# A change to a kernel

A Trainium2 kernel in raw Bass. Each change is traced through the code before it is run; then its result is given, and at the end why.

## The inputs

From the reference program:

~~~python
kernel_name = 'mk_decoder_preln_d2_seqx_r8_ee9d0e'
~~~

The reference program's inputs, by name, type and shape:

~~~text
x: float32 [2, 512, 128]
ctx_1024: float32 [2, 154, 128]
mask_BxSxS2_bk1: bool [2, 512, 154]
L0_attn_w_qkv: float32 [384, 128]
L0_attn_w_proj: float32 [128, 128]
L0_attn_q_norm_w: float32 [8]
L0_attn_k_norm_w: float32 [8]
L0_xattn_Wq: float32 [128, 1024]
L0_xattn_Wk: float32 [128, 1024]
L0_xattn_Wv: float32 [128, 1024]
L0_xattn_Wo: float32 [1024, 128]
L0_xattn_bo: float32 [128]
L0_ffn_ln1_w: float32 [128]
L0_ffn_c_attn_w: float32 [128, 384]
L0_ffn_c_proj_w: float32 [128, 128]
L0_ffn_ln2_w: float32 [128]
L0_ffn_router_w: float32 [128, 8]
L0_ffn_w1: float32 [128, 2048]
L0_ffn_w2: float32 [2048, 128]
L1_xattn_Wq: float32 [128, 128]
L1_xattn_bq: float32 [128]
L1_xattn_Wk: float32 [128, 128]
L1_xattn_bk: float32 [128]
L1_xattn_Wv: float32 [128, 128]
L1_xattn_bv: float32 [128]
L1_ffn_rw1: float32 [128, 128]
L1_ffn_rb1: float32 [128]
L1_ffn_rw2: float32 [128, 8]
L1_ffn_rb2: float32 [8]
L1_ffn_we1: float32 [8, 128, 512]
L1_ffn_be1: float32 [8, 512]
L1_ffn_we2: float32 [8, 512, 128]
L1_ffn_be2: float32 [8, 128]
~~~

## The kernel

This version passes the check below. Parts that the changes do not touch are left out, as marked.

~~~python
from contextlib import ExitStack
import concourse.bass as bass
from concourse import mybir
P = 128
NB = 2
# ... lines 6 to 11 stand in the diff
XD = 64
XC = H * XD // P
NP = H // 2
TERM = 6
SLOT = 64
E = 8
F0 = 256 // P
F1 = 512 // P
# ... lines 20 to 23 left out
X_SCALE = XD ** -0.5
# ... lines 25 to 32 left out
PT_AT = [0, TOK, 2 * TOK, TOK + 384]
C_ID, C_CAUSAL, C_CAUSALT, C_COS, C_SIN, C_TRI, C_END = 0, 128, 640, 768, 800, 832, 896
def decoder(nc, a, out):
    with ExitStack() as ctx:
        def sb(name, shape, dt=FP):
            return ctx.enter_context(nc.sbuf_tensor(name, shape, dt))
# ... lines 39 to 43 left out
        bank = [ctx.enter_context(nc.psum_tensor(f"bank{i}", [P, 512], FP)) for i in range(8)]
        con = sb("con", [P, C_END])
        ident = con[:, C_ID:C_ID + P]
        ident_bf = sb("ident_bf", [P, P], BF)
        causal = con[:, C_CAUSAL:C_CAUSAL + TOK]
# ... lines 49 to 55 left out
        early = sb("early", [P, 4, H * XD])
        wq_x, wk_x, wv_x = early[:, 0, :], early[:, 1, :], early[:, 2, :]
        wo_x = early[:, 3, :].rearrange("p (c n) -> p c n", c=XC)
        ctxT = sb("ctxT", [P, NB * CTX])
        mask8 = sb("mask8", [P, NB * NT, CTX], U8)
        mask = sb("mask", [P, NB * NT, CTX])
# ... lines 62 to 64 left out
        cols = sb("cols", [P, 3 + E * F1])
        bq, bk, rb1, be1 = cols[:, 0:1], cols[:, 1:2], cols[:, 2:3], cols[:, 3:3 + E * F1]
        wq_l1 = sb("wq_l1", [P, 3, P])
        router = sb("router", [P, E])
# ... lines 69 to 79 stand in the diff
        zT = sb("zT", [P, NB, TOK])
        ln_stats = sb("ln_stats", [P, NT, 6])
        ln_mv = sb("ln_mv", [P, NT, 2])
# ... lines 83 to 87 left out
        qk = sb("qk", [P, 2, NT * H, HD])
        rest = sb("rest", [P, 2, NT * H, HD])
        sq, rope_b = rest, rest
        rms_v = sb("rms_v", [P, 2 * NT * H])
        rms_l = sb("rms_l", [P, 2 * NT * H])
        rms_0 = sb("rms_0", [P, 2 * NT * H])
        rms_t = sb("rms_t", [P, 2 * NT * H])
        rope_c = sb("rope_c", [P, 2, NT, HD])
# ... lines 96 to 121 stand in the diff
        g_e = sb("g_e", [P, NT, E])
        g_cmp = sb("g_cmp", [P, NT * E, E])
        g_eq = sb("g_eq", [P, NT * E, E])
        g_rank = sb("g_rank", [P, NT * E])
        g_sum = sb("g_sum", [P, NT])
        gate = sb("gate", [P, NB, NT, E])
        gateT = sb("gateT", [E, TOK])
# ... lines 129 to 143 left out
        k1T = sb("k1T", [P, NB, CTX])
# ... lines 145 to 192 left out
        pre_full, pre_done = sem("pre_full"), sem("pre_done")
        block = ctx.enter_context(nc.Block())
        @block.sync
        def _(sp):
            for group, dst, src in loads:
                if group == "moe1":
                    sp.wait_ge(x_added, 4)
                sp.dma_start(dst, src).then_inc(sem(f"load_{group}"), 16)
            out_v = out.rearrange("b (t p) c -> p (b t) c", p=P)
            for b in range(NB):
                sp.wait_ge(x_added, 12 + b + 1)
                sp.dma_start(out_v[:, tiles(b), :], x[:, tiles(b), :]).then_inc(x_stored, 16)
            sp.wait_ge(x_stored, 16 * NB)
        @block.tensor
        def _(pe):
            mm, tr = nc.tensor.matmul, nc.tensor.transpose
            def context():
                i = 0
                def start():
                    if i >= 4:
                        pe.wait_ge(pre_done, i - 3)
                    return bank[i % 4]
                loaded(pe, "ctx")
                loaded(pe, "wk_x")
                for b in range(NB):
                    for c in range(XC):
                        o = start()
                        mm(o[:, 0:CTX], wk_x[:, c * P:c * P + P], ctxT[:, b * CTX:b * CTX + CTX],
                           start=True, stop=True).then_inc(pre_full, 1)
# ... lines 222 to 234 stand in the diff
                    mm(o[:, 0:CTX], wq_l1[:, 1, :], ctxT[:, b * CTX:b * CTX + CTX],
                       start=True, stop=True).then_inc(pre_full, 1)
                    i += 1
                    for h in range(2):
                        o = start()
                        at = b * CTX + h * HC
                        mm(o[0:HC, 0:P], ctxT[:, at:at + HC], wq_l1[:, 2, :],
                           start=True, stop=True).then_inc(pre_full, 1)
                        i += 1
            def transpose_z(s, b):
                pe.wait_ge(z_ready, 2 * s + b + 1)
                for t in range(NT):
                    last = tr(bank[0][:, t * P:t * P + P], z[:, NT * b + t, :], ident)
                last.then_inc(zT_full, 1)
                pe.wait_ge(zT_ready, zt_index(s, b) + 1)
            def causal_attention(s, b):
# ... lines 251 to 260 left out
                pe.wait_ge(S("qk_copied"), 2 * (b + 1))
                def to_qkT(u):
# ... lines 263 to 268 left out
                    for i, src in enumerate((qs, ks)):
                        for t in range(NT):
                            at = t * H + 2 * u
# ... lines 272 to 274 left out
                def raw_scores(u, some):
                    g = NP * b + u
                    pe.wait_ge(S("qkT_ready"), g + 1)
                    for i in some:
# ... lines 279 to 281 left out
                        hh, t = i % 2, i // 2
# ... lines 283 to 286 left out
                def to_qmT(u):
                    g = NP * b + u
                    pe.wait_ge(S("max_ready"), g + 1)
                    if g:
                        pe.wait_ge(S("qmT_ready"), g)
                    o = bank[0][:].bitcast(BF)
                    for t in range(NT):
                        at = t * H + 2 * u
                        last = tr(o[:, t * P:t * P + P],
                                  qs[:, at:at + 2, :].rearrange("p h c -> p (h c)"), ident_bf[:])
                    last.then_inc(S("qmT_full"), 1)
                def scores(u, c):
                    g = NP * b + u
                    m = 6 * g + c
                    if m >= 3:
                        pe.wait_ge(S("pT_ready"), m - 2)
                    o = bank[4 + m % 3]
                    r = slice(SLOT * (c // 3), SLOT * (c // 3) + SLOT)
                    for j, at in CHUNKS[c % 3]:
                        q0, w = j, (NT - j) * P
                        mm(o[:, at:at + w], qkT[r, g % 2, TOK + j * P:TOK + j * P + P],
                           qmT[r, g % 2, q0 * P:TOK], start=True, stop=False)
                        last = mm(o[:, at:at + P], ident_bf[:], causalT_bf[:], start=False, stop=True)
# ... lines 310 to 344 stand in the diff
                loaded(pe, "proj0" if s == 0 else "att2")
                pe.wait_ge(S("oT_ready"), b + 1)
                for t in range(NT):
                    last = mm(bank[7][:, t * P:t * P + P], oT[:, t * P:t * P + P], w_proj[n][:],
                              start=True, stop=True)
                last.then_inc(S("proj_full"), 1)
            def cross_attention(b):
# ... lines 352 to 355 left out
                for c in range(XC):
                    n = XC * b + c
                    if c >= 2:
                        pe.wait_ge(S("q_ready"), n - 1)
                    mm(bank[c % 2][:], wq_x[:, c * P:c * P + P], zT[:, b, :], start=True, stop=True)\
                        .then_inc(S("q_full"), 1)
                pe.wait_ge(S("q_ready"), XC * (b + 1))
                def scores(i):
                    g = XC * NT * b + i
                    c, t = i // NT, i % NT
                    if g >= 2:
                        pe.wait_ge(S("max_done"), g - 1)
                    for hh in range(2):
                        r = slice(XD * hh, XD * hh + XD)
                        last = mm(bank[2 * (g % 2) + hh][:, 0:CTX], qTx[r, c, t * P:t * P + P],
                                  kTx[r, b, c, :], start=True, stop=True)
# ... lines 372 to 414 stand in the diff
                    for c in range(XC):
                        last = mm(bank[7][:, t * P:t * P + P], oxT[:, c, t * P:t * P + P], wo_x[:, c, :],
                                  start=(c == 0), stop=(c == XC - 1))
                last.then_inc(S("proj_full"), 1)
            def experts(s, b):
                n, fc = (0, F0) if s == 3 else (1, F1)
# ... lines 421 to 423 left out
                if s == 3:
                    loaded(pe, "router")
                    for t in range(NT):
                        last = mm(bank[1][:, t * E:t * E + E], zT[:, b, t * P:t * P + P], router[:],
                                  start=True, stop=True)
                else:
                    loaded(pe, "l1r")
                    mm(bank[2][:], rw1[:], zT[:, b, :], start=True, stop=True).then_inc(S("r_full"), 1)
                    pe.wait_ge(S("r_ready"), b + 1)
                    for t in range(NT):
                        last = mm(bank[1][:, t * E:t * E + E], rT[:, t * P:t * P + P], rw2[:],
# ... lines 435 to 471 left out
            def divergence_attention(b):
                S = lambda name: sem(f"d_{name}")
                pe.wait_ge(x_added, 8 + b)
                pe.wait_ge(S("p_ready"), NT * (b + 1))
# ... lines 476 to 499 left out
                last.then_inc(S("o_full"), 1)
            def cross_attention_1(b):
# ... lines 502 to 504 left out
                mm(bank[1][:], wq_l1[:, 0, :], zT[:, b, :], start=True, stop=True).then_inc(S("q_full"), 1)
# ... lines 506 to 510 left out
                for t in range(NT):
                    pe.wait_ge(S("p_ready"), NT * b + t + 1)
# ... lines 513 to 516 left out
                    if t % 2:
                        last.then_inc(S("pT_full"), 1)
                pe.wait_ge(S("pT_ready"), 2 * (b + 1))
# ... lines 520 to 524 left out
                last.then_inc(S("o_full"), 1)
# ... lines 526 to 528 left out
            for b in range(NB):
                if b == 0:
                    pe.wait_ge(pre_done, PRE)
                causal_attention(0, b)
            for b in range(NB):
                cross_attention(b)
            for b in range(NB):
                causal_attention(2, b)
            for b in range(NB):
                experts(3, b)
            for b in range(NB):
                divergence_attention(b)
            for b in range(NB):
                cross_attention_1(b)
            for b in range(NB):
                experts(6, b)
        @block.scalar
        def _(act):
            af = nc.scalar.activation
            own = sem("act_own")
            own_n = [0]
            def link(ins):
                own_n[0] += 1
# ... lines 552 to 557 stand in the diff
                link(af(ln_log[:], ln_var[:], ACT.Ln))
                af(ln_r0[:], ln_log[:], ACT.Exp, scale=-0.5).then_inc(log_out, 1)
            def copy_zT(s, b):
                act.wait_ge(zT_full, zt_index(s, b) + 1)
                nc.scalar.copy(zT[:, b, :], bank[0][:]).then_inc(zT_ready, 1)
            def context():
                i = 0
                for b in range(NB):
                    for c in range(XC):
                        i += 1
                        act.wait_ge(pre_full, i)
# ... lines 569 to 581 stand in the diff
                    act.wait_ge(pre_full, i)
                    af(k1T[:, b, :], bank[(i - 1) % 4][:, 0:CTX], ACT.Identity, bias=bk).then_inc(pre_done, 1)
                    for h in range(2):
                        i += 1
                        act.wait_ge(pre_full, i)
                        nc.scalar.copy(v1[:, b, h, :], bank[(i - 1) % 4][0:HC, 0:P]).then_inc(pre_done, 1)
            def causal_attention(s, b):
                S = lambda name: sem(f"a{s}_{name}")
                copy_zT(s, b)
                for t in range(2):
                    act.wait_ge(S("qkv_full"), NT * b + t + 1)
                    rows_t = slice(t * H, t * H + H)
# ... lines 594 to 600 stand in the diff
                    af(rms_0[:], rms_l[:], ACT.Exp, scale=-0.5).then_inc(S("rms_out"), 1)
                act.wait_ge(S("qk_ready"), b + 1)
                n = NT * H
                def parts(i, dst, at, times):
                    src = (qk[:, i] if at == 0 else rest[:, i]).unsqueeze(2).to_broadcast([P, n, times, HD])
                    return nc.scalar.copy(dst[:, :, at:at + times * HD].rearrange("p n (r d) -> p n r d", r=times), src)
# ... lines 607 to 611 left out
                def copy_qkT(u):
                    g = NP * b + u
                    act.wait_ge(S("qkT_full"), g + 1)
                    nc.scalar.copy(qkT[:, g % 2, :], bank[1][:].bitcast(BF)).then_inc(S("qkT_ready"), 1)
                def copy_qmT(u):
                    g = NP * b + u
# ... lines 618 to 637 stand in the diff
                S = lambda name: sem(f"x_{name}")
                copy_zT(1, b)
                for c in range(XC):
                    act.wait_ge(S("q_full"), XC * b + c + 1)
                    nc.scalar.copy(qTx[:, c, :], bank[c % 2][:]).then_inc(S("q_ready"), 1)
                n = XC * NT
# ... lines 644 to 669 stand in the diff
                copy_zT(s, b)
                if s == 6:
                    act.wait_ge(S("r_full"), b + 1)
                    af(rT[:], bank[2][:], ACT.Silu, bias=rb1).then_inc(S("r_ready"), 1)
                act.wait_ge(S("gate_in"), b + 1)
                af(g_e[:], logit[:], ACT.Exp).then_inc(S("gate_out"), 1)
                for e in range(E):
                    for c in range(fc):
# ... lines 678 to 681 left out
                        f = e * fc + c
                        if s == 3:
                            ins = af(hT[:, m % 8, :], bank[2 + m % 4][:], ACT.Gelu)
# ... lines 685 to 690 stand in the diff
            def divergence_attention(b):
                S = lambda name: sem(f"d_{name}")
                act.wait_ge(S("max_ready"), b + 1)
                for t in range(NT):
                    ins = af(a_e[:, t, :], z[:, NT * b + t, :], ACT.Exp, bias=a_max[:, t:t + 1],
                             accum_out=a_sum[:, t:t + 1])
                link(ins)
                af(a_log[:], a_sum[:], ACT.Ln).then_inc(S("log_ready"), 1)
# ... lines 699 to 701 left out
                for t in range(NT):
                    af(a_p[:, t, :], z[:, NT * b + t, :], ACT.Exp, bias=a_nb[:, t:t + 1])\
                        .then_inc(S("p_ready"), 1)
                act.wait_ge(S("t_full"), 2 * b + 1)
                nc.scalar.copy(a_pT, bank[0][:]).then_inc(S("t_ready"), 1)
                act.wait_ge(S("t_full"), 2 * b + 2)
                nc.scalar.copy(a_lpT, bank[1][:]).then_inc(S("t_ready"), 1)
                act.wait_ge(S("ent_ready"), b + 1)
                for t in range(NT):
                    act.wait_ge(S("s_full"), NT * b + t + 1)
                    af(b_p[:, t, :], bank[2 + t][:], ACT.Exp, bias=a_nent[:, t:t + 1],
                       accum_out=b_sum[:, t:t + 1]).then_inc(S("e_ready"), 1)
                for t in range(NT):
                    act.wait_ge(S("eT_full"), NT * b + t + 1)
                    nc.scalar.copy(b_pT[:, t, :], bank[t % 2][:]).then_inc(S("eT_ready"), 1)
            def cross_attention_1(b):
# ... lines 718 to 720 left out
                af(oT[:, :], bank[1][:], ACT.Identity, bias=bq).then_inc(S("q_ready"), 1)
                act.wait_ge(S("neg_ready"), b + 1)
                for t in range(NT):
                    af(b_p[:, t, 0:CTX], bank[2 + t // 2][:, t % 2 * CTX:t % 2 * CTX + CTX], ACT.Exp,
                       bias=c_neg[:, t:t + 1], scale=L1X_SCALE, accum_out=b_sum[:, t:t + 1])\
                        .then_inc(S("p_ready"), 1)
# ... lines 727 to 732 stand in the diff
            stages = [lambda b: causal_attention(0, b), cross_attention, lambda b: causal_attention(2, b),
                      lambda b: experts(3, b), divergence_attention, cross_attention_1, lambda b: experts(6, b)]
            for s, stage in enumerate(stages):
                for b in range(NB):
# ... lines 737 to 742 left out
        def _(dve):
            v = nc.vector
            own = sem("dve_own")
            own_n = [0]
            def link(ins):
                own_n[0] += 1
                ins.then_inc(own, 1)
                dve.wait_ge(own, own_n[0])
            norms = [0]
            def inverse_root(r, r0, var, tmp):
                link(v.tensor_tensor(tmp, r0, r0, ALU.mult))
                link(v.tensor_tensor(tmp, tmp, var, ALU.mult))
                link(v.tensor_scalar(tmp, tmp, -0.5, 1.5, ALU.mult, ALU.add))
                link(v.tensor_tensor(r, r0, tmp, ALU.mult))
            def layer_norm(b, src, dst, weight=None, done=None):
                norms[0] += 1
                for t in range(NT):
                    ins = v.bn_stats(ln_stats[:, t, :], src[:, NT * b + t, :])
                link(ins)
                for t in range(NT):
                    ins = v.bn_aggr(ln_mv[:, t, :], ln_stats[:, t, :])
# ... lines 764 to 768 left out
                for t in range(NT):
                    ins = v.tensor_scalar(dst[:, NT * b + t, :], src[:, NT * b + t, :], ln_mv[:, t, 0:1],
                                          ln_r[:, t:t + 1], ALU.subtract, ALU.mult)
                if weight is not None:
                    link(ins)
                    d = dst[:, tiles(b), :]
                    ins = v.tensor_tensor(d, d, weight.unsqueeze(1).to_broadcast([P, NT, P]), ALU.mult)
                if done is None:
                    link(ins)
                else:
                    ins.then_inc(done, 1)
# ... lines 780 to 786 left out
                else:
                    layer_norm(b, x, z, done=z_ready)
            def make_constants():
# ... lines 790 to 797 stand in the diff
                loaded(dve, "qk_w")
                link(v.tensor_scalar(qk_w[:, 0, :], qk_w[:, 0, :], SELF_SCALE, None, ALU.mult))
                half = HD // 2
                for i in range(2):
                    v.tensor_tensor(rope_c[:, i], cos, qk_w[:, i, :].unsqueeze(1).to_broadcast([P, NT, HD]),
                                    ALU.mult)
                    for h in range(2):
                        link(v.tensor_tensor(
                            rope_s[:, i, :, half * h:half * h + half], sin[:, :, half * h:half * h + half],
                            qk_w[:, i, half - half * h:HD - half * h].unsqueeze(1).to_broadcast([P, NT, half]),
                            ALU.mult))
            def causal_attention(s, b):
                S = lambda name: sem(f"a{s}_{name}")
                for t in range(2, NT):
                    dve.wait_ge(S("qkv_full"), NT * b + t + 1)
                    rows_t = slice(t * H, t * H + H)
                    src = bank[1 + t][:, 0:3 * P].rearrange("p (j h d) -> p j h d", j=3, h=H)
# ... lines 815 to 821 stand in the diff
                n = NT * H
                both = qk[:].rearrange("p i n d -> p (i n) d")
                link(v.memset(qs[:, :, TERM * HD:TERM * HD + 2], 0.0))
                if s == 0:
                    link(v.tensor_tensor(sq[:].rearrange("p i n d -> p (i n) d"), both, both, ALU.mult))
                    link(v.tensor_reduce(rms_v[:], sq[:].rearrange("p i n d -> p (i n) d"), AX, ALU.add))
                    v.tensor_scalar(rms_v[:], rms_v[:], 1.0 / HD, EPS_RMS, ALU.mult, ALU.add)\
# ... lines 829 to 832 left out
                    link(v.tensor_tensor(both, both, rms_l[:].unsqueeze(2).to_broadcast([P, 2 * n, HD]), ALU.mult))
                    half = HD // 2
                    for i in range(2):
                        for h in range(2):
                            sh = slice(half * h, half * h + half)
                            so = slice(half - half * h, HD - half * h)
                            link(v.tensor_tensor(
                                rope_b[:, i, :, sh].rearrange("p (t h) d -> p t h d", t=NT),
                                qk[:, i, :, so].rearrange("p (t h) d -> p t h d", t=NT),
                                rope_s[:, i, :, sh].unsqueeze(2).to_broadcast([P, NT, H, half]), ALU.mult))
                        q_i = qk[:, i].rearrange("p (t h) d -> p t h d", t=NT)
                        link(v.tensor_tensor(q_i, q_i, rope_c[:, i].unsqueeze(2).to_broadcast([P, NT, H, HD]),
# ... lines 845 to 858 left out
                def maxima(u):
                    g = NP * b + u
                    for i in range(8):
# ... lines 862 to 864 left out
                        hh, t = i % 2, i // 2
                        w = (t + 1) * P
                        v.tensor_tensor_reduce(s_scr[:, i % 4, 0:w], bank[2 + hh][:, 0:w], causal[:, TOK - w:TOK], 1.0,
                                               LOWEST, ALU.add, ALU.max, top[:, g % 2, t, hh:hh + 1])\
                            .then_inc(S("max_done"), 1)
                    dve.wait_ge(S("max_done"), 8 * (g + 1))
                    q_t = qs.rearrange("p (t h) c -> p t h c", t=NT)[:, :, 2 * u:2 * u + 2, :]
                    link(v.tensor_scalar(q_t[:, :, :, TERM * HD], top[:, g % 2], -1.0, None, ALU.mult))
# ... lines 873 to 891 stand in the diff
                                bank[7][:].rearrange("p (t c) -> p t c", t=NT), ALU.add).then_inc(x_added, 1)
                dve.wait_ge(x_added, 2 * s + b + 1)
            def cross_attention(b):
                S = lambda name: sem(f"x_{name}")
# ... lines 896 to 901 stand in the diff
                    t = i % NT
                    dve.wait_ge(S("s_full"), g + 1)
                    if g >= 2:
                        dve.wait_ge(S("p_ready"), g - 1)
                    for hh in range(2):
                        ins = v.tensor_tensor_reduce(xs[:, g % 2, hh, :], bank[2 * (g % 2) + hh][:, 0:CTX],
                                                     mask[:, NT * b + t, :], 1.0, LOWEST, ALU.add, ALU.max,
                                                     xtop[:, g % 2, hh:hh + 1])
                    ins.then_inc(S("max_done"), 1)
# ... lines 911 to 930 stand in the diff
                dve.wait_ge(S("proj_full"), b + 1)
                v.tensor_tensor(xb, xb, bank[7][:].rearrange("p (t c) -> p t c", t=NT), ALU.add)\
                    .then_inc(x_added, 1)
                dve.wait_ge(x_added, 2 + b + 1)
            def experts(s, b):
                S = lambda name: sem(f"m{s}_{name}")
                dve.wait_ge(S("logit_full"), b + 1)
                src = bank[1][:, 0:NT * E].rearrange("p (t e) -> p t e", t=NT)
                if s == 3:
                    link(v.tensor_copy(logit[:], src))
                else:
                    loaded(dve, "l1r")
                    link(v.tensor_tensor(logit[:], src, rb2[:].unsqueeze(1).to_broadcast([P, NT, E]), ALU.add))
                link(v.tensor_reduce(g_max[:], logit[:], AX, ALU.max))
                v.tensor_tensor(logit[:], logit[:], g_max[:].unsqueeze(2).to_broadcast([P, NT, E]), ALU.subtract)\
# ... lines 946 to 948 left out
                if s == 3:
                    link(v.tensor_reduce(g_sum[:], g_e[:], AX, ALU.add))
                    link(v.reciprocal(g_sum[:], g_sum[:]))
                    link(v.tensor_tensor(g_e[:], g_e[:], g_sum[:].unsqueeze(2).to_broadcast([P, NT, E]), ALU.mult))
# ... lines 953 to 955 left out
                for t in range(NT):
# ... lines 957 to 961 left out
                    ins = v.tensor_tensor(ge, ge, tri, ALU.mult)
# ... lines 963 to 973 left out
                for e in range(E):
                    g = E * b + e
                    dve.wait_ge(S("e_full"), g + 1)
                    for t in range(NT):
                        dst = total[:, NT * b + t, :]
                        ins = v.scalar_tensor_tensor(dst, bank[6 + g % 2][:, t * P:t * P + P], gate[:, b, t, e:e + 1],
                                                     dst, ALU.mult, ALU.add)
                    ins.then_inc(S("e_done"), 1)
# ... lines 982 to 988 left out
            def divergence_attention(b):
# ... lines 990 to 1002 left out
                dve.wait_ge(S("p_ready"), NT * (b + 1))
                for t in range(NT):
                    ins = v.tensor_tensor_reduce(a_scr[:, t, :], a_p[:, t, :], a_lp[:, t, :], 1.0, 0.0, ALU.mult,
                                                 ALU.add, a_ent[:, t:t + 1])
                link(ins)
                v.tensor_scalar(a_nent[:], a_ent[:], -1.0, None, ALU.mult).then_inc(S("ent_ready"), 1)
                dve.wait_ge(S("e_ready"), NT * (b + 1))
                link(v.reciprocal(b_rs[:], b_sum[:]))
                dve.wait_ge(S("o_full"), b + 1)
                for t in range(NT):
                    xt = x[:, NT * b + t, :]
                    ins = v.scalar_tensor_tensor(xt, bank[7][:, t * P:t * P + P], b_rs[:, t:t + 1], xt,
                                                 ALU.mult, ALU.add)
                ins.then_inc(x_added, 1)
                dve.wait_ge(x_added, 8 + b + 1)
            def cross_attention_1(b):
# ... lines 1019 to 1024 left out
                for i in range(2):
                    ins = v.tensor_reduce(c_max[:, 2 * i:2 * i + 2],
                                          bank[2 + i][:, 0:2 * CTX].rearrange("p (t k) -> p t k", t=2), AX, ALU.max)
                link(ins)
                v.tensor_scalar(c_neg[:], c_max[:], -L1X_SCALE, None, ALU.mult).then_inc(S("neg_ready"), 1)
                dve.wait_ge(S("p_ready"), NT * (b + 1))
                link(v.reciprocal(b_rs[:], b_sum[:]))
                dve.wait_ge(S("o_full"), b + 1)
                for t in range(NT):
                    xt = x[:, NT * b + t, :]
                    ins = v.scalar_tensor_tensor(xt, bank[7][:, t * P:t * P + P], b_rs[:, t:t + 1], xt,
                                                 ALU.mult, ALU.add)
                ins.then_inc(x_added, 1)
                dve.wait_ge(x_added, 10 + b + 1)
            loaded(dve, "x")
            for b in range(NB):
                next_input(0, b)
            make_constants()
            dve.wait_ge(pre_done, PRE)
            stages = [lambda b: causal_attention(0, b), cross_attention, lambda b: causal_attention(2, b),
                      lambda b: experts(3, b), divergence_attention, cross_attention_1, lambda b: experts(6, b)]
            for s, stage in enumerate(stages):
                for b in range(NB):
# ... lines 1048 to 1054 stand in the diff
    import numpy as np
    import concourse.bacc as bacc
    from concourse.bass_utils import run_bass_kernel_spmd
# ... lines 1058 to 1062 left out
    con[:, C_CAUSAL + TOK - P:C_CAUSAL + TOK] = np.where(r[None, :] <= r[:, None], 0.0, -3.0e38)
    con[:, C_CAUSALT:C_CAUSALT + P] = np.where(r[:, None] <= r[None, :], 0.0, -3.0e38)
    freqs = np.float32(32.0) ** (-np.arange(0, HD, 2, dtype=np.float32) / np.float32(HD))
    ang = np.arange(TOK, dtype=np.float32)[:, None] * freqs[None, :].astype(np.float32)
# ... lines 1067 to 1072 left out
    cols = np.concatenate([arr("L1_xattn_bq").reshape(1, P), arr("L1_xattn_bk").reshape(1, P),
                           arr("L1_ffn_rb1").reshape(1, P), arr("L1_ffn_be1").reshape(E * F1, P)]).T
    ins = {
# ... lines 1076 to 1099 left out
~~~

## The check

Each version is built for the chip and then run in the instruction-level simulator with its race detector on. The run must end, and the outputs must be finite and agree with the reference within bounds. A version can fail by a data race, a semaphore race, a deadlock, NaN or inf, wrong values, a read of memory that it has not written, or a refusal by the build. The simulator fills memory that was never written with NaN and refuses most reads of bytes that still belong to an earlier tile.

## Change 1, to the kernel above

~~~diff
--- before.py
+++ after.py
@@ -6,6 +6,8 @@
 NT = 4
 TOK = NT * P
 CTX = 154
+REM = CTX - P
+RP = 32
 HC = CTX // 2
 H = 16
 HD = 8
@@ -69,11 +71,12 @@
         rw1 = sb("rw1", [P, P])
         rw2 = sb("rw2", [P, E])
         be2 = sb("be2", [E, P])
-        values_x = sb("values_x", [P, NB * 2 * H * (XD + 1)])
-        vx = values_x[0:HC, :].rearrange("p (b h n d) -> p b h n d", b=NB, h=2, n=H)
+        values_x = sb("values_x", [P, 2 * NB * H * XD])
+        vx = values_x[:, 0:NB * H * XD].rearrange("p (b n d) -> p b n d", b=NB, n=H)
+        vr = values_x[0:2 * RP, NB * H * XD:].rearrange("p (b c n) -> p b c n", b=NB, c=XC)
         w1 = [sb("w1_l0", [P, E * F0 * P]), early[:].rearrange("p a n -> p (a n)")]
         w2 = [sb("w2_l0", [P, E * F0, P]),
-              values_x[:, 0:E * F1 * P].rearrange("p (c n) -> p c n", n=P)]
+              values_x[:].rearrange("p (c n) -> p c n", n=P)]
         x = sb("x", [P, NB * NT, P])
         y = sb("y", [P, NB * NT, P])
         z = sb("z", [P, NB * NT, P])
@@ -96,26 +99,29 @@
         rope_s = sb("rope_s", [P, 2, NT, HD])
         slots = sb("slots", [P, 2, NT * H * SLOT], BF)
         qs, ks = (slots[:, i, :].rearrange("p (n c) -> p n c", c=SLOT) for i in range(2))
-        v9 = sb("v9", [P, NB, NT, H, HD + 1])
+        v9 = sb("v9", [P, NT, H, 32])
+        o_quad = sb("o_quad", [P, TOK])
         qkT = sb("qkT", [P, 2, 2 * TOK], BF)
         qmT = sb("qmT", [P, 2, TOK], BF)
         s_scr = sb("s_scr", [P, 4, TOK])
         top = sb("top", [P, 2, NT, 2])
         pT = sb("pT", [P, 2, 2, 5 * TOK // 2])
-        rsum = sb("rsum", [P, NT, 2])
+        rsum = sb("rsum", [P, NT, 4])
         o_tok = sb("o_tok", [P, NT, P])
         oT = sb("oT", [P, TOK])
         kTx = sb("kTx", [P, NB, XC, CTX])
         wide = sb("wide", [P, 8, TOK])
         qTx = oxT = hT = wide
-        xs = sb("xs", [P, 2, 2, CTX])
         xtop = sb("xtop", [P, 2, 2])
         xneg = sb("xneg", [P, 2, 2])
-        xp = sb("xp", [P, 2, 2, CTX])
-        xpT = sb("xpT", [HC, 2, 4 * P])
-        xrs = sb("xrs", [P, 2, 2])
-        ox = pT[:].rearrange("p a h n -> p (a h n)")[:, 0:NT * XC * P].rearrange(
-            "p (t c n) -> p t c n", t=NT, c=XC)
+        xsum = sb("xsum", [P, 3, 2])
+        xrs = sb("xrs", [P, 3, 2])
+        flat = pT[:].rearrange("p a h n -> p (a h n)")
+        xpT = flat[:, 0:4 * TOK].rearrange("p (a h q) -> p a h q", a=2, h=2)
+        xrT = flat[0:2 * RP, 4 * TOK:6 * TOK].rearrange("p (a q) -> p a q", a=2)
+        xp = flat[:, 6 * TOK:6 * TOK + 6 * CTX].rearrange("p (a h k) -> p a h k", a=3, h=2)
+        xq = flat[:, 9 * TOK:9 * TOK + 6 * RP].rearrange("p (a h k) -> p a h k", a=3, h=2)
+        xs = flat[:, 8 * TOK:8 * TOK + 4 * CTX].rearrange("p (a h k) -> p a h k", a=2, h=2)
         rT = sb("rT", [P, TOK])
         logit = sb("logit", [P, NT, E])
         g_max = sb("g_max", [P, NT])
@@ -222,13 +228,19 @@
                         i += 1
                 loaded(pe, "wv_x")
                 for b in range(NB):
+                    at = b * CTX
+                    for w in range(2):
+                        o = start()
+                        mm(o[:], ctxT[:, at:at + P], wv_x[:, 512 * w:512 * w + 512],
+                           start=True, stop=True).then_inc(pre_full, 1)
+                        i += 1
+                    o = start()
+                    by_head = wv_x.rearrange("p (c h d) -> p c h d", h=2, d=XD)
                     for h in range(2):
-                        for w in range(2):
-                            o = start()
-                            at = b * CTX + h * HC
-                            mm(o[0:HC, :], ctxT[:, at:at + HC], wv_x[:, 512 * w:512 * w + 512],
-                               start=True, stop=True).then_inc(pre_full, 1)
-                            i += 1
+                        last = mm(o[RP * h:RP * h + REM, :], ctxT[:, at + P:at + CTX], by_head[:, :, h, :],
+                                  start=True, stop=True)
+                    last.then_inc(pre_full, 1)
+                    i += 1
                 loaded(pe, "l1kv")
                 for b in range(NB):
                     o = start()
@@ -310,35 +322,45 @@
                     last.then_inc(S("scores_full"), 1)
                 def values(u, hh):
                     g = NP * b + u
-                    if hh == 0 and g:
-                        pe.wait_ge(S("o_done"), g)
+                    if u % 2 == 0 and hh == 0 and g:
+                        pe.wait_ge(S("o_done"), g // 2)
                     pe.wait_ge(S("pT_ready"), 6 * g + 3 * (hh + 1))
+                    quarter = 32 * (2 * (u % 2) + hh)
+                    for j in range(NT):
+                        w = (NT - j) * P
+                        last = mm(bank[7][quarter:quarter + 32, j * P:TOK], v9[:, j, 2 * u + hh, :],
+                                  pT[:, g % 2, hh, PT_AT[j]:PT_AT[j] + w], start=(j == 0), stop=(j == NT - 1))
+                    last.then_inc(S("o_full"), 1)
+                def turn_outputs(u):
+                    pe.wait_ge(S("quad_ready"), (NP * b + u + 1) // 2)
                     for t in range(NT):
-                        at = (2 * t + hh) * (HD + 1)
-                        for j in range(t + 1):
-                            col = PT_AT[j] + (t - j) * P
-                            last = mm(bank[7][:, at:at + HD + 1], pT[:, g % 2, hh, col:col + P],
-                                      v9[:, b, j, 2 * u + hh, :], start=(j == 0), stop=(j == t))
-                    if hh:
-                        last.then_inc(S("o_full"), 1)
+                        last = tr(bank[7][:, t * P:t * P + P], o_quad[:, t * P:t * P + P], ident)
+                    last.then_inc(S("quad_full"), 1)
                 to_qkT(0)
                 raw_scores(0, range(8))
-                for u in range(NP):
+                for u in range(NP + 1):
+                    if u < NP:
+                        to_qmT(u)
                     if u + 1 < NP:
                         to_qkT(u + 1)
-                    to_qmT(u)
-                    pe.wait_ge(S("qmT_ready"), NP * b + u + 1)
-                    for c in range(3):
-                        scores(u, c)
+                    if u:
+                        values(u - 1, 0)
+                    if u < NP:
+                        pe.wait_ge(S("qmT_ready"), NP * b + u + 1)
+                        for c in range(3):
+                            scores(u, c)
                     if u + 1 < NP:
                         raw_scores(u + 1, range(4))
-                    for c in range(3, 6):
-                        scores(u, c)
+                    if u:
+                        values(u - 1, 1)
+                    if u < NP:
+                        for c in range(3, 6):
+                            scores(u, c)
                     if u + 1 < NP:
                         raw_scores(u + 1, range(4, 8))
-                    values(u, 0)
-                    values(u, 1)
-                pe.wait_ge(S("o_done"), NP * (b + 1))
+                    if u and u % 2 == 0:
+                        turn_outputs(u - 1)
+                pe.wait_ge(S("o_done"), NP // 2 * (b + 1))
                 for t in range(NT):
                     last = tr(bank[0][:, t * P:t * P + P], o_tok[:, t, :], ident)
                 last.then_inc(S("oT_full"), 1)
@@ -372,43 +394,43 @@
                     last.then_inc(S("s_full"), 1)
                 def transposes(i):
                     g = XC * NT * b + i
-                    pe.wait_ge(S("p_ready"), g + 1)
-                    if g >= 2:
-                        pe.wait_ge(S("pT_ready"), g - 1)
-                    o = bank[4 + g % 2]
+                    t = i % NT
+                    pe.wait_ge(S("p_normed"), g + 1)
+                    if g % 2 == 0 and g >= 4:
+                        pe.wait_ge(S("pT_ready"), g // 2 - 1)
+                    if t == 0 and g >= 4:
+                        pe.wait_ge(S("rT_ready"), g // NT)
+                    o = bank[4 + g // 2 % 2]
                     for hh in range(2):
-                        for h in range(2):
-                            k = 2 * hh + h
-                            last = tr(o[0:HC, k * P:k * P + P], xp[:, g % 2, hh, h * HC:h * HC + HC], ident)
-                    last.then_inc(S("pT_full"), 1)
-                def values(i):
-                    g = XC * NT * b + i
-                    c = i // NT
-                    pe.wait_ge(S("pT_ready"), g + 1)
-                    if g >= 2:
-                        pe.wait_ge(S("o_done"), g - 1)
-                    o = bank[6 + g % 2]
-                    for hh in range(2):
-                        for h in range(2):
-                            k = 2 * hh + h
-                            last = mm(o[:, (XD + 1) * hh:(XD + 1) * (hh + 1)], xpT[:, g % 2, k * P:k * P + P],
-                                      vx[:, b, h, 2 * c + hh, :], start=(h == 0), stop=(h == 1))
-                    last.then_inc(S("o_full"), 1)
+                        at = (2 * (g % 2) + hh) * P
+                        last = tr(o[:, at:at + P], xp[:, g % 3, hh, 0:P], ident)
+                    if g % 2:
+                        last.then_inc(S("pT_full"), 1)
+                    last = tr(bank[6][0:2 * RP, t * P:t * P + P], xq[:, g % 3].rearrange("p h k -> p (h k)"), ident)
+                    last.then_inc(S("rT_full"), 1)
+                def values(c, part):
+                    g = XC * b + c
+                    if part == 0:
+                        pe.wait_ge(S("pT_ready"), 2 * g + 2)
+                        if g:
+                            pe.wait_ge(S("oT_ready"), g)
+                    if part < 2:
+                        mm(bank[7][XD * part:XD * part + XD, :], vx[:, b, 2 * c + part, :],
+                           xpT[:, g % 2, part, :], start=True, stop=False)
+                    else:
+                        pe.wait_ge(S("rT_ready"), g + 1)
+                        mm(bank[7][:], vr[:, b, c, :], xrT[:, g % 2, :], start=False, stop=True,
+                           skip_group_check=True).then_inc(S("o_full"), 1)
                 n = XC * NT
-                for i in range(n + 3):
+                for i in range(n + 7):
                     if i < n:
                         scores(i)
-                    if 2 <= i < n + 2:
-                        transposes(i - 2)
-                    if i >= 3:
-                        values(i - 3)
-                pe.wait_ge(S("o_done"), n * (b + 1))
-                for c in range(XC):
-                    if c >= 2:
-                        pe.wait_ge(S("oT_ready"), XC * b + c - 1)
-                    for t in range(NT):
-                        last = tr(bank[c % 2][:, t * P:t * P + P], ox[:, t, c, :], ident)
-                    last.then_inc(S("oT_full"), 1)
+                    if 3 <= i < n + 3:
+                        transposes(i - 3)
+                    for part in range(3):
+                        c, r = divmod(i - 8 - part, NT)
+                        if r == 0 and 0 <= c < XC:
+                            values(c, part)
                 loaded(pe, "wo_x")
                 pe.wait_ge(S("oT_ready"), XC * (b + 1))
                 for t in range(NT):
@@ -552,6 +574,8 @@
                 ins.then_inc(own, 1)
                 act.wait_ge(own, own_n[0])
             norms = [0]
+            def use_log_exp():
+                nc.scalar.preload_act_table_set("natural_log_exp_and_others")
             def layer_norm():
                 norms[0] += 1
                 act.wait_ge(log_in, norms[0])
@@ -569,13 +593,19 @@
                         nc.scalar.copy(kTx[:, b, c, :], bank[(i - 1) % 4][:, 0:CTX]).then_inc(pre_done, 1)
                 act.wait_ge(setup, 1)
                 for b in range(NB):
+                    for w in range(2):
+                        i += 1
+                        act.wait_ge(pre_full, i)
+                        nc.scalar.copy(vx[:, b, 8 * w:8 * w + 8, :],
+                                       bank[(i - 1) % 4][:].rearrange("p (h d) -> p h d", d=XD))\
+                            .then_inc(pre_done, 1)
+                    i += 1
+                    act.wait_ge(pre_full, i)
                     for h in range(2):
-                        for w in range(2):
-                            i += 1
-                            act.wait_ge(pre_full, i)
-                            nc.scalar.copy(vx[:, b, h, 8 * w:8 * w + 8, 0:XD],
-                                           bank[(i - 1) % 4][0:HC, :].rearrange("p (h d) -> p h d", d=XD))\
-                                .then_inc(pre_done, 1)
+                        r = slice(RP * h, RP * h + REM)
+                        last = nc.scalar.copy(vr[r, b, :, XD * h:XD * h + XD],
+                                              bank[(i - 1) % 4][r, :].rearrange("p (c d) -> p c d", d=XD))
+                    last.then_inc(pre_done, 1)
                 loaded(act, "cols")
                 for b in range(NB):
                     i += 1
@@ -594,7 +624,7 @@
                     src = bank[1 + t][:, 0:3 * P].rearrange("p (j h d) -> p j h d", j=3, h=H)
                     af(qk[:, 0, rows_t, :], src[:, 0], ACT.Copy, scale=1.0 if s == 0 else SELF_SCALE)
                     nc.scalar.copy(qk[:, 1, rows_t, :], src[:, 1])
-                    nc.scalar.copy(v9[:, b, t, :, 0:HD], src[:, 2]).then_inc(S("qk_copied"), 1)
+                    nc.scalar.copy(v9[:, t, :, 0:HD], src[:, 2]).then_inc(S("qk_copied"), 1)
                 if s == 0:
                     act.wait_ge(S("rms_in"), b + 1)
                     link(af(rms_l[:], rms_v[:], ACT.Ln))
@@ -618,20 +648,26 @@
                     act.wait_ge(S("qmT_full"), g + 1)
                     nc.scalar.copy(qmT[:, g % 2, :], bank[0][:].bitcast(BF)[:, 0:TOK])\
                         .then_inc(S("qmT_ready"), 1)
+                def copy_quad(u):
+                    act.wait_ge(S("o_full"), 2 * (NP * b + u + 1))
+                    nc.scalar.copy(o_quad[:], bank[7][:]).then_inc(S("quad_ready"), 1)
                 copy_qkT(0)
                 for u in range(NP):
                     g = NP * b + u
+                    copy_qmT(u)
                     if u + 1 < NP:
                         copy_qkT(u + 1)
-                    copy_qmT(u)
-                    if g >= 2:
-                        act.wait_ge(S("o_full"), g - 1)
                     for c in range(6):
+                        if g >= 2 and c % 3 == 0:
+                            act.wait_ge(S("o_full"), 2 * g - 3 + c // 3)
                         m = 6 * g + c
                         act.wait_ge(S("scores_full"), m + 1)
                         at, w = TOK * (c % 3), TOK if c % 3 < 2 else TOK // 2
                         af(pT[:, g % 2, c // 3, at:at + w], bank[4 + m % 3][:, 0:w], ACT.Exp)\
                             .then_inc(S("pT_ready"), 1)
+                        if c == 3 and u and u % 2 == 0:
+                            copy_quad(u - 1)
+                copy_quad(NP - 1)
                 act.wait_ge(S("oT_full"), b + 1)
                 nc.scalar.copy(oT[:, :], bank[0][:]).then_inc(S("oT_ready"), 1)
             def cross_attention(b):
@@ -644,26 +680,27 @@
                 def exps(i):
                     g = n * b + i
                     act.wait_ge(S("neg_ready"), g + 1)
-                    if g >= 2:
-                        act.wait_ge(S("pT_full"), g - 1)
+                    if g >= 3:
+                        act.wait_ge(S("rT_full"), g - 2)
                     for hh in range(2):
-                        last = af(xp[:, g % 2, hh, :], xs[:, g % 2, hh, :], ACT.Exp,
-                                  bias=xneg[:, g % 2, hh:hh + 1], scale=X_SCALE)
+                        last = af(xp[:, g % 3, hh, 0:CTX], xs[:, g % 2, hh, :], ACT.Exp,
+                                  bias=xneg[:, g % 2, hh:hh + 1], scale=X_SCALE,
+                                  accum_out=xsum[:, g % 3, hh:hh + 1])
                     last.then_inc(S("p_ready"), 1)
-                def copy_pT(i):
-                    g = n * b + i
+                def copy_pT(k):
+                    g = n // 2 * b + k
                     act.wait_ge(S("pT_full"), g + 1)
-                    if g >= 2:
-                        act.wait_ge(S("o_full"), g - 1)
-                    nc.scalar.copy(xpT[:, g % 2, :], bank[4 + g % 2][0:HC, :]).then_inc(S("pT_ready"), 1)
-                for i in range(n + 1):
+                    if g >= 4:
+                        act.wait_ge(S("o_full"), g // 2 - 1)
+                    at = g % 2 * 2 * P
+                    nc.scalar.copy(xpT[:, g // 2 % 2, :, at:at + 2 * P].rearrange("p h (t q) -> p t h q", t=2),
+                                   bank[4 + g % 2][:].rearrange("p (t h q) -> p t h q", t=2, h=2))\
+                        .then_inc(S("pT_ready"), 1)
+                for i in range(n + 2):
                     if i < n:
                         exps(i)
-                    if i >= 1:
-                        copy_pT(i - 1)
-                for c in range(XC):
-                    act.wait_ge(S("oT_full"), XC * b + c + 1)
-                    nc.scalar.copy(oxT[:, c, :], bank[c % 2][:]).then_inc(S("oT_ready"), 1)
+                    if i >= 3 and i % 2:
+                        copy_pT((i - 3) // 2)
             def experts(s, b):
                 fc = F0 if s == 3 else F1
                 S = lambda name: sem(f"m{s}_{name}")
@@ -685,6 +722,7 @@
                         else:
                             ins = af(hT[:, m % 8, :], bank[2 + m % 4][:], ACT.Silu, bias=be1[:, f:f + 1])
                         ins.then_inc(S("h_ready"), 1)
+                use_log_exp()
                 if s == 6:
                     act.wait_ge(S("gT_full"), b + 1)
                     nc.scalar.copy(gateT[:], bank[0][0:E, :]).then_inc(S("gT_ready"), 1)
@@ -727,6 +765,7 @@
                 for i in range(2):
                     act.wait_ge(S("pT_full"), 2 * b + i + 1)
                     nc.scalar.copy(b_pT[0:HC, i, :], bank[4 + i][0:HC, :]).then_inc(S("pT_ready"), 1)
+            use_log_exp()
             layer_norm()
             layer_norm()
             context()
@@ -790,8 +829,9 @@
                 loaded(dve, "con")
                 v.tensor_copy(ident_bf[:], ident)
                 v.tensor_copy(causalT_bf[:], con[:, C_CAUSALT:C_CAUSALT + P])
-                v.memset(v9[:, :, :, :, HD:HD + 1], 1.0)
-                v.memset(vx[:, :, :, :, XD:XD + 1], 1.0)
+                link(v.memset(v9[:, :, :, HD:32], 0.0))
+                v.memset(v9[:, :, :, HD:HD + 1], 1.0)
+                v.memset(vr, 0.0)
                 v.memset(qs[:, :, TERM * HD:SLOT], 0.0)
                 link(v.memset(ks[:, :, TERM * HD:SLOT], 0.0))
                 v.memset(ks[:, :, TERM * HD:TERM * HD + 2], 1.0).then_inc(setup, 1)
@@ -815,7 +855,7 @@
                     v.tensor_scalar(qk[:, 0, rows_t, :], src[:, 0], 1.0 if s == 0 else SELF_SCALE, None,
                                     ALU.mult)
                     v.tensor_copy(qk[:, 1, rows_t, :], src[:, 1])
-                    ins = v.tensor_copy(v9[:, b, t, :, 0:HD], src[:, 2])
+                    ins = v.tensor_copy(v9[:, t, :, 0:HD], src[:, 2])
                 ins.then_inc(S("v_ready"), 1)
                 dve.wait_ge(S("v_ready"), b + 1)
                 dve.wait_ge(S("qk_copied"), 2 * (b + 1))
@@ -873,19 +913,19 @@
                     v.scalar_tensor_tensor(q_t[:, :, :, TERM * HD + 1], top[:, g % 2], -1.0,
                                            q_t[:, :, :, TERM * HD], ALU.mult, ALU.subtract)\
                         .then_inc(S("max_ready"), 1)
-                def outputs(u):
-                    g = NP * b + u
-                    dve.wait_ge(S("o_full"), g + 1)
-                    o = bank[7][:, 0:2 * NT * (HD + 1)].rearrange("p (t h d) -> p t h d", t=NT, h=2)
+                def outputs(k):
+                    dve.wait_ge(S("quad_full"), NP // 2 * b + k + 1)
+                    o = bank[7][:].rearrange("p (t h d) -> p t h d", t=NT, h=4)
                     link(v.reciprocal(rsum[:], o[:, :, :, HD]))
-                    dst = o_tok[:].rearrange("p t (h d) -> p t h d", h=H)[:, :, 2 * u:2 * u + 2, :]
-                    v.tensor_tensor(dst, o[:, :, :, 0:HD], rsum[:].unsqueeze(3).to_broadcast([P, NT, 2, HD]),
+                    dst = o_tok[:].rearrange("p t (h d) -> p t h d", h=H)[:, :, 4 * k:4 * k + 4, :]
+                    v.tensor_tensor(dst, o[:, :, :, 0:HD], rsum[:].unsqueeze(3).to_broadcast([P, NT, 4, HD]),
                                     ALU.mult).then_inc(S("o_done"), 1)
                 maxima(0)
-                for u in range(NP):
+                for u in range(NP + 1):
                     if u + 1 < NP:
                         maxima(u + 1)
-                    outputs(u)
+                    if u and u % 2 == 0:
+                        outputs(u // 2 - 1)
                 dve.wait_ge(S("proj_full"), b + 1)
                 dst = x if s == 0 else y
                 v.tensor_tensor(dst[:, tiles(b), :], dst[:, tiles(b), :],
@@ -896,6 +936,7 @@
                 n = XC * NT
                 if b == 0:
                     loaded(dve, "mask")
+                    v.memset(xq, 0.0)
                     link(v.tensor_scalar(mask[:], mask8[:], LOWEST, None, ALU.mult))
                 def maxima(i):
                     g = n * b + i
@@ -911,20 +952,37 @@
                     dve.wait_ge(S("max_done"), g + 1)
                     v.tensor_scalar(xneg[:, g % 2, :], xtop[:, g % 2, :], -X_SCALE, None, ALU.mult)\
                         .then_inc(S("neg_ready"), 1)
-                def outputs(i):
+                def norm(i):
                     g = n * b + i
-                    c, t = i // NT, i % NT
+                    dve.wait_ge(S("p_ready"), g + 1)
+                    link(v.reciprocal(xrs[:, g % 3, :], xsum[:, g % 3, :]))
+                    v.tensor_tensor(xq[:, g % 3, :, 0:REM], xp[:, g % 3, :, P:CTX],
+                                    xrs[:, g % 3, :].unsqueeze(2).to_broadcast([P, 2, REM]), ALU.mult)
+                    for hh in range(2):
+                        p = xp[:, g % 3, hh, 0:P]
+                        ins = v.tensor_scalar(p, p, xrs[:, g % 3, hh:hh + 1], None, ALU.mult)
+                    ins.then_inc(S("p_normed"), 1)
+                def copy_rT(c):
+                    g = XC * b + c
+                    dve.wait_ge(S("rT_full"), NT * (g + 1))
+                    if g >= 2:
+                        dve.wait_ge(S("o_full"), g - 1)
+                    v.tensor_copy(xrT[:, g % 2, :], bank[6][0:2 * RP, :]).then_inc(S("rT_ready"), 1)
+                def copy_oT(c):
+                    g = XC * b + c
                     dve.wait_ge(S("o_full"), g + 1)
-                    o = bank[6 + g % 2][:, 0:2 * (XD + 1)].rearrange("p (h d) -> p h d", h=2)
-                    link(v.reciprocal(xrs[:, g % 2], o[:, :, XD]))
-                    v.tensor_tensor(ox[:, t, c, :].rearrange("p (h d) -> p h d", h=2), o[:, :, 0:XD],
-                                    xrs[:, g % 2].unsqueeze(2).to_broadcast([P, 2, XD]), ALU.mult)\
-                        .then_inc(S("o_done"), 1)
-                for i in range(n + 3):
+                    v.tensor_copy(oxT[:, c, :], bank[7][:]).then_inc(S("oT_ready"), 1)
+                for i in range(n + 12):
                     if i < n:
                         maxima(i)
-                    if i >= 3:
-                        outputs(i - 3)
+                    if 1 <= i < n + 1:
+                        norm(i - 1)
+                    c, r = divmod(i - 7, NT)
+                    if r == 0 and 0 <= c < XC:
+                        copy_rT(c)
+                    c, r = divmod(i - 11, NT)
+                    if r == 0 and 0 <= c < XC:
+                        copy_oT(c)
                 xb = x[:, tiles(b), :]
                 loaded(dve, "rows")
                 link(v.tensor_tensor(xb, xb, bo.unsqueeze(1).to_broadcast([P, NT, P]), ALU.add))
@@ -1048,7 +1106,7 @@
                     stage(b)
                     if s < 6:
                         next_input(s + 1, b)
-PRE = NB * XC + NB * 4 + NB * 3
+PRE = NB * (XC + 3 + 3)
 def zt_index(s, b):
     return 2 * s + b - (2 if s > 4 else 0)
 def kernel(**inputs):
~~~

### Trace

1. The hunks in order.
   - Constants REM=26 and RP=32 are added.
   - values_x becomes 4096 floats, split into vx (keys 0-127) and vr (64 rows, the remainder). w2 views all of it.
   - v9 loses its batch index and widens to 32 columns. o_quad is new, and rsum has 4 columns. xs, xp, xpT, xrT and xq become views of pT through `flat`. xsum is new.
   - The context stage has 3 value products per batch, over banks 0-3 and pre_full/pre_done.
   - PE causal: values go to quarters of bank 7 and turn_outputs is added. Semaphores o_full, quad_ready, quad_full and o_done are used, and the loop is shifted.
   - PE cross: transposes use banks 4-6 and values use bank 7, with p_normed, pT_ready, rT_ready and oT_ready.
   - ACT: table preloads, the vx/vr copies, the v9 copy, copy_quad, exps with xsum, and copy_pT per pair.
   - DVE: memsets, the v9 copy, outputs per four heads, norm, copy_rT and copy_oT. PRE changes.

2. Space. v9 grows from 1152 to 2048 floats and o_quad adds 512. Against that, xs and xp give back 616 each, xpT gives back 1024 and values_x gives back 64. The total shrinks. w2 needs E*F1*P = 8*4*128 = 4096, which equals 2*2*16*64.

3. Context counts. Per batch there are 8 key products, 2+1 value products and 3 layer-1 products, so PRE = 2*14 = 28. PE increments once per trip and ACT once per bank. For vr, partitions 0-25 and 32-57 of the bank are written and the same ones are read. The six padding rows of each half come from `v.memset(vr, 0.0)`. That memset precedes `link(v.memset(ks...))` and the final increment of `setup`, on which ACT waits before writing vr. This closes.

4. v9 without b. Can batch 1 overwrite it while batch 0's values read it? ACT and DVE write after qkv_full of batch 1. That matmul stands on PE behind all of batch 0's values, and the Trainium skill's tensor-engine page says matmuls complete in program order. Columns 9-31 are zeroed once, behind a link, before the ones column is set.

5. PE causal values. For u=0, hh=0 the quarter is 0. j=0 with start covers columns 0-511, then j=1,2,3 cover 128-511, 256-511 and 384-511. Each quarter is its own 32-partition quadrant, so one start does not clear another's bits. For u=3, hh=1 the quarter is 96, a legal start. Every row of bank 7 is written after u=1.

6. Causal waits. ACT at g, c=0 waits o_full 2g-3, the count after values(g-2,0), which is issued in trip g-1. At c=3 it waits 2g-2, after values(g-2,1). For g=2 these are 1 and 2. copy_quad(1) at u=2, c=3 waits o_full 4. values(1,1) stands before scores(2,3), so that arrives. turn_outputs(1) waits quad_ready 1, and DVE outputs(0) waits quad_full 1. values(2,0) waits `g // 2` = 1 on o_done, and DVE gives it in its trip 2 after maxima(3), whose raw scores PE issued before. Last trip: turn_outputs(7) waits quad_ready 4, given by `copy_quad(NP - 1)`. Batch 1, u=0 has g=8 and waits 4, which has arrived. No cycle appears here.

7. The reordered to_qmT and to_qkT. ACT copies qmT first and then qkT, as PE produces them. The max_ready for u comes from raw scores of the previous trip. This closes.

8. The views of pT. flat has 2*2*1280 = 5120 floats, and TOK = 512.
   - xpT: 0 to 2048.
   - xrT: 2048 to 3072.
   - xp: 3072 to 3072+6*154 = 3996.
   - xs: 4096 to 4096+4*154 = 4712.
   - xq: 4608 to 4608+6*32 = 4800.

   xs ends at 4712 and xq begins at 4608, so 104 floats are shared on every partition. In xs, offset 512 is slot a=1, h=1, k=50 (3*154 = 462, and 512-462 = 50). In xq, the first 104 floats are all of slot 0 (64 floats), head 0 of slot 1, and 8 floats of head 1 of slot 1.

9. Does anything keep these uses apart in time? DVE trip i=1 in batch 0: maxima(1) writes xs[:,1,:,:], including xs[:,1,1,50:154], and increments neg_ready to 2. ACT exps(1) waits `neg_ready` >= 2 and reads xs[:,1,1,:]. DVE goes on to norm(0), which waits `dve.wait_ge(S("p_ready"), g + 1)` = 1. Only exps(0) meets that. After the reciprocal, norm(0) writes xq[:,0,:,0:26]. That is floats 4608-4633 and 4640-4665, or xs[1,1,50:76] and xs[1,1,82:108].
   Nothing orders this write with exps(1): exps(1) raises p_ready to 2, and norm(0) waits for 1 only. The ACT read and the DVE write of the same bytes are therefore unordered. The same pair recurs at every odd g with (g-1)%3 below 2, for instance g=3 does not have it in slot 2, and g=5 has it in slot 1.

10. The opposite direction. maxima(3) writes xs[:,1,1,50:154] over xq slot 0 after s_full 4 and p_ready 2. PE issues transposes(0) after scores(3) in the same trip, and it reads xq slot 0. No wait of maxima(3) names rT_full or any PE read, so a second unordered pair exists and normalised weights can be replaced by raw scores. The zero padding of xq is also lost, though the padding rows of vr are zero.

11. Remaining places. The xrT rewrite waits o_full g-1. For xp, exps at g>=3 waits rT_full g-2, after the transpose of g-3. Bank 7 in cross starts at quadrants 0-1 and 2-3, then the remainder product accumulates over both without start. The next group waits oT_ready. The loops end at n+7 and n+12: the last values(7,2) falls at i = 38 and the last copy_oT(7) at i = 39, both inside. No hang is visible.

12. Weighing. The causal stage and the setup trace cleanly. The overlap of xs and xq is fixed by arithmetic, and the unordered DVE write against the ACT read is met in the second tile of the first cross attention, on every schedule a race detector judges by semaphores. Wrong values would follow only behind it. The forecast is a data race on pT's bytes between norm(0) and exps(1).

Verdict before the run: it fails with a data race (chance of passing: 4 in 100).

### Result

The version failed with a data race.

~~~text
RaceCondition: Single-core race (core 0)
WRITE(pT) without proper synchronization with prior op READ(pT) which is Activation instruction #215, but this WRITE is only synchronized with Activation instructions through #213.
Prior Instruction I-4476 : ACT Activation out=[dt.float32@pT_set+3534:[[5120, 128], [1, 154]], dt.float32@xsum_set+3:[[6, 128], [1, 1]]] in=[dt.float32@pT_set+4558:[[5120, 128], [1, 154]], dt.float32@xneg_set+3:[[4, 128], [1, 1]], 0.125, 0] func=ActivationFunctionType.Exp  update:S[x_p_ready]++1
Current Instruction I-6344 : DVE TensorTensor wait:S[dve_own]>=87 out=[dt.float32@pT_set+4608:[[5120, 128], [32, 2], [1, 26]]] in=[dt.float32@pT_set+3200:[[5120, 128], [154, 2], [1, 26]], dt.float32@xrs_set:[[6, 128], [1, 2], [0, 26]]] op=AluOpType.mult 
~~~

## Why change 1 failed

Another version passed the same check. Against the failing version:

~~~diff
--- before.py
+++ after.py
@@ -120,7 +120,7 @@
         xpT = flat[:, 0:4 * TOK].rearrange("p (a h q) -> p a h q", a=2, h=2)
         xrT = flat[0:2 * RP, 4 * TOK:6 * TOK].rearrange("p (a q) -> p a q", a=2)
         xp = flat[:, 6 * TOK:6 * TOK + 6 * CTX].rearrange("p (a h k) -> p a h k", a=3, h=2)
-        xq = flat[:, 9 * TOK:9 * TOK + 6 * RP].rearrange("p (a h k) -> p a h k", a=3, h=2)
+        xq = flat[:, 9 * TOK + P:9 * TOK + P + 6 * RP].rearrange("p (a h k) -> p a h k", a=3, h=2)
         xs = flat[:, 8 * TOK:8 * TOK + 4 * CTX].rearrange("p (a h k) -> p a h k", a=2, h=2)
         rT = sb("rT", [P, TOK])
         logit = sb("logit", [P, NT, E])
@@ -416,7 +416,7 @@
                             pe.wait_ge(S("oT_ready"), g)
                     if part < 2:
                         mm(bank[7][XD * part:XD * part + XD, :], vx[:, b, 2 * c + part, :],
-                           xpT[:, g % 2, part, :], start=True, stop=False)
+                           xpT[:, g % 2, part, :], start=True, stop=True)
                     else:
                         pe.wait_ge(S("rT_ready"), g + 1)
                         mm(bank[7][:], vr[:, b, c, :], xrT[:, g % 2, :], start=False, stop=True,
~~~

Five views share `flat`. `xs` starts at 8*512 = 4096 and holds 4*154 = 616 floats, so it ends at 4712. `xq` starts at 9*512 = 4608, so 104 floats per partition belong to both.

The message names the pair. The prior read at `pT_set+4558` is `xs[:, 1, 1, :]`, since 4096+3*154 = 4558. Its output at +3534 is `xp` slot 1, head 1. The write at `pT_set+4608`, `[[32, 2], [1, 26]]`, covers 4608-4633 and 4640-4665, and its input at +3200 is slot 0. These are likely `exps(1)` and `norm(0)`.

`norm(0)` waits only for `p_ready` 1, which `exps(0)` gives. `exps(1)` raises it to 2. The write is therefore ordered with Activation work through #213, and the read is #215. The rule is in the message: a write needs synchronization with the prior read.

In the repair, `9 * TOK + P` moves `xq` to 4736-4928, past 4712 and inside 5120. The bytes become disjoint, so this is a cure for the reported race. The passing version also sets `stop=True` on the first two value products of bank 7. That line touches no byte of `xs` or `xq`, so it plays no part in this race; whether the old flag would have failed on its own is not run. In the kernel before the change, `xs` was its own tensor.

A chip would be exposed too. The Trainium skill's architecture page calls unsynced concurrent access to the same memory a real hazard, and ACT could exponentiate weights in place of scores. How often the timing meets it is not run.

The trace in hindsight. The forecast was right. Step 8 decided it with 4712 against 4608, and step 9 named the exact floats, 4608-4633 and 4640-4665, and the missing wait. Recounted, the numbers hold: PRE 28, slots overlapping for g = 1, 5 and 7 but not 3, and last trips 38 and 39. 

Step 10's second pair, `maxima(3)` against the PE read of `xq` slot 0, also follows from the code, but the run stopped before showing it. The passing version lacks it, since `xq` now begins at 4736.

Steps 4 and 6 rest partly on left-out PE lines. The pass of the near version settles them for the simulator only.

To carry over. When separate buffers become slices of one flat tensor, write each slice's start and end in numbers and compare every pair. For any overlap, look for a wait that orders each write after the other view's reads.
